# A change to a kernel

A Trainium2 kernel in raw Bass. Each change is traced through the code before it is run; then its result is given, and at the end why.

## The inputs

From the reference program:

~~~python
kernel_name = 'mk_seq_preln_d1_jaxref_r8_2951e1'
_drawn_inputs = setup_inputs
def setup_inputs(seed: int=0):
    np.random.seed(seed)
    _w = jnp.asarray
    def _L0_attn_setup():
        import jax, jax.numpy as jnp
        import numpy as np
        DIM = 128
        HEADS = 16
        DIM_HEAD = 64
        SCALE = 16.0
        EPS = 1e-05
        def layernorm(x, g):
            mean = jnp.mean(x, axis=-1, keepdims=True)
            var = jnp.var(x, axis=-1, keepdims=True)
            return (x - mean) * jax.lax.rsqrt(var + EPS) * g
        def l2norm(t):
            return t / jnp.maximum(jnp.linalg.norm(t, axis=-1, keepdims=True), 1e-12)
        key = jax.random.key(seed)
        ks = jax.random.split(key, 5)
        inner = HEADS * DIM_HEAD
        x = jax.random.normal(ks[0], (2, 256, DIM), dtype=jnp.float32)
        Wq = jax.random.normal(ks[1], (inner, DIM), dtype=jnp.float32) * 0.02
        Wkv = jax.random.normal(ks[2], (2 * DIM_HEAD, DIM), dtype=jnp.float32) * 0.02
        Wout = jax.random.normal(ks[3], (DIM, inner), dtype=jnp.float32) * 0.02
        g1 = jnp.ones((DIM,), dtype=jnp.float32)
        g2 = jnp.ones((DIM,), dtype=jnp.float32)
        return {'x': x, 'g1': g1, 'Wq': Wq, 'Wkv': Wkv, 'Wout': Wout, 'g2': g2}
    _L0_attn_in = _L0_attn_setup()
    def _L0_ffn_setup():
        import jax, jax.numpy as jnp
        import numpy as np
        import math
        N_EXP = 8
        TOP_K = 2
        CAPACITY_FACTOR = 1.25
        def _capacity(num_tokens):
            cap = math.floor(TOP_K * CAPACITY_FACTOR * num_tokens / N_EXP)
            cap += cap % 2
            return int(cap)
        key = jax.random.key(seed)
        k1, k2, k3, k4 = jax.random.split(key, 4)
        B, C, d = (4, 128, 128)
        x = jax.random.normal(k1, (B, C, d), dtype=jnp.float32)
        w_g = jax.random.normal(k2, (d, N_EXP), dtype=jnp.float32) * 0.02
        c_fc = jax.random.normal(k3, (N_EXP, d, 4 * d), dtype=jnp.float32) * 0.02
        c_proj = jax.random.normal(k4, (N_EXP, 4 * d, d), dtype=jnp.float32) * 0.02
        return {'x': x, 'w_g': w_g, 'c_fc': c_fc, 'c_proj': c_proj}
    _L0_ffn_in = _L0_ffn_setup()
    _d = {'L0_attn_x': _L0_attn_in['x'], 'L0_attn_g1': _L0_attn_in['g1'], 'L0_attn_Wq': _L0_attn_in['Wq'], 'L0_attn_Wkv': _L0_attn_in['Wkv'], 'L0_attn_Wout': _L0_attn_in['Wout'], 'L0_attn_g2': _L0_attn_in['g2'], 'L0_ffn_w_g': _L0_ffn_in['w_g'], 'L0_ffn_c_fc': _L0_ffn_in['c_fc'], 'L0_ffn_c_proj': _L0_ffn_in['c_proj']}
    _x0 = _d['L0_attn_x']
    _d['L0_attn_x'] = jax.random.normal(jax.random.fold_in(jax.random.key(seed), 1), (8, 512, 128), dtype=_x0.dtype)
    del _x0
    return _d
def setup_inputs(seed=0):
    import zlib
    import numpy as np
    out = dict(_drawn_inputs(seed))
    spreads = {'L0_attn_g1': (1.0, 0.2), 'L0_attn_g2': (1.0, 0.2)}
    factors = {}
    for name, (base, spread) in spreads.items():
        noise = np.random.default_rng([zlib.crc32(name.encode()), seed]).standard_normal(out[name].shape)
        drawn = base * np.exp(spread * noise) if base else spread * noise
        out[name] = jnp.asarray(drawn.astype(out[name].dtype))
    for name, factor in factors.items():
        out[name] = (out[name] * factor).astype(out[name].dtype)
    return out
~~~

## The kernel

This version passes the check below. Parts that the changes do not touch are left out, as marked.

~~~python
from contextlib import ExitStack
import numpy as np
import concourse.bass as bass
from concourse import mybir
ALU = mybir.AluOpType
ACT = mybir.ActivationFunctionType
F32 = mybir.dt.float32
BF16 = mybir.dt.bfloat16
F32R = mybir.dt.float32r
U32 = mybir.dt.uint32
I32 = mybir.dt.int32
AX_X = mybir.AxisListType.X
P = 128
TOPK = 2
EPS = 1e-5
SCALE = 16.0
# ... lines 17 to 34 stand in the diff
    B, N, D = x.shape
    NT = N // P
    T = B * N
    HD = wqT.shape[1]
    DH = wkvT.shape[1] // 2
    H = HD // DH
    PAIRS = H // 2
    E = w_g.shape[1]
# ... lines 43 to 47 left out
    GT = 2
# ... lines 49 to 65 left out
    with ExitStack() as ctx:
        def sb(name, shape, dt=F32):
            return ctx.enter_context(nc.sbuf_tensor(name, shape, dt))
        def ps(name, shape, dt=F32):
            return ctx.enter_context(nc.psum_tensor(name, shape, dt))
        def sem(name):
            return ctx.enter_context(nc.semaphore(name))
# ... lines 73 to 76 left out
        wo_sb = sb("wo_sb", [P, PAIRS, D])
# ... lines 78 to 81 left out
        before = sb("before", [P, P], BF16)
# ... lines 83 to 96 left out
        kv_sb = sb("kv_sb", [P, NT, 2 * DH])
# ... lines 98 to 100 left out
        k_two = sb("k_two", [P, NT, 2, DH])
        q_tok = sb("q_tok", [P, NT, HD])
        q_sq = sb("q_sq", [P, 8, N])
        q_ss = sb("q_ss", [P, 2, NT, 8])
        q_tmp = sb("q_tmp", [P, NT, 8])
        minus_half = sb("minus_half", [P, NT])
        q_unit = sb("q_unit", [P, 2, NT, 8])
# ... lines 108 to 117 stand in the diff
        yn = sb("yn", [P, NT, D])
        x1_all = sb("x1_all", [P, B * NT, D])
# ... lines 120 to 124 left out
        rows = sb("rows", [P, NT, TOPK, ROW])
        x1T = sb("x1T", [P, N])
        logits = sb("logits", [P, NT, E])
# ... lines 128 to 151 left out
        y_sb = sb("y_sb", [P, 2, GT, D])
        hT_flat = hT[:].rearrange("p a c n -> p (a c n)")
        wq_in_sb = hT_flat[:, 0:HD]
        wkv_in_sb = hT_flat[:, HD:HD + 2 * DH]
# ... lines 156 to 170 stand in the diff
            "xn_ready", "xnT_ps", "xnT_hi_ready", "xnT_ready", "kv_ps", "kv_out", "q_ps",
# ... lines 172 to 184 stand in the diff
        (xtT_ps, xtT_ready, h_ready, gelu_done, y2_ps, y2_ready, dest_ready) = [sem(n) for n in (
            "xtT_ps", "xtT_ready", "h_ready", "gelu_done", "y2_ps", "y2_ready", "dest_ready")]
        sent = [sem(f"sent{i}") for i in range(2)]
        comb_loaded = [sem(f"comb_loaded{i}") for i in range(4)]
        (comb_sum, out_ready, stored) = [sem(n) for n in ("comb_sum", "out_ready", "stored")]
        block = ctx.enter_context(nc.Block())
        def bank(job):
            return rotating[ORDER.index(job) % 2]
        def past(n):
            return max(n, 0) if isinstance(n, int) else n
# ... lines 195 to 201 left out
        def prob_block(jt, it):
            return {0: it * P, 1: 512 + (it - 1) * P, 2: 1024 + (it - 2) * P, 3: 896}[jt]
# ... lines 204 to 260 left out
        def _(pool):
# ... lines 262 to 276 left out
            def keys_norm(n):
# ... lines 278 to 280 left out
                for a in range(2):
                    last = nc.gpsimd.tensor_tensor(k_two[:, :, a, :], kv_sb[:, :, 0:DH],
# ... lines 283 to 288 left out
            def q_scale(n, half, its):
                pool.wait_ge(q_root, ROOT_STEPS * (2 * n + half + 1))
                for it in its:
                    q = q_tok[:, it, half * 512:half * 512 + 512].rearrange("p (h d) -> p h d", d=DH)
                    nc.gpsimd.tensor_tensor(q, q, q_unit[:, half, it, :].unsqueeze(2).broadcast_to([P, 8, DH]),
                                            ALU.mult).then_inc(q_normed, 1)
            def causal(b, p, s):
                pool.wait_ge(exp_done, 24 * b + 3 * p + s + 1)
                pool.sem_inc(waits_apart, 1)
                for jt, i0, n, c in score_blocks(s):
                    v = probs[:, p % 2, :, 512 * s + c:512 * s + c + P]
# ... lines 300 to 305 stand in the diff
                        pool.wait_ge(slots_ready, b + 1)
                        pool.wait_ge(x1_kept, b + 1)
# ... lines 308 to 315 left out
            pool.dma_start(dispatch_init, pad_rows[:].rearrange("p q r -> p (q r)").unsqueeze(1).broadcast_to(
# ... lines 317 to 319 left out
                q_scale(0, half, range(NT))
            def run(b, has_rows, has_next):
# ... lines 322 to 332 stand in the diff
            run(0, False, True)
            run(1, False, True)
# ... lines 335 to 340 stand in the diff
            pool.wait_ge(init_done, 16)
            def groups(m):
# ... lines 343 to 359 left out
        def _(act):
            def q_copy(n, j):
                half, it = divmod(j, NT)
                act.wait_ge(q_ps, 8 * n + j + 1)
                act.wait_ge(qT_ps, past(8 * n))
                act.wait_ge(q_summed, past(8 * n))
                src = bank(f"q{j}")
                nc.scalar.copy(q_tok[:, it, half * 512:half * 512 + 512], src[:])
                nc.scalar.activation(q_sq[:, j, :], src[:], ACT.Square).then_inc(q_squared, 1)
            def qT_copy(n, p):
                act.wait_ge(qT_ps, 8 * n + p + 1)
# ... lines 371 to 387 stand in the diff
                n = (512, 512, 256)[s]
                c = 512 * s
                slot = (p + s) % 2
                nc.scalar.activation(probs[:, p % 2, :, c:c + n], scores[slot][:, :, 0:n], ACT.Exp,
                                     scale=SCALE).then_inc(exp_done, 1)
# ... lines 393 to 424 stand in the diff
                    g = GROUPS * m + k
                    act.wait_ge(h_ready, g + 1)
                    act.wait_ge(y2_ps, past(g - 1))
# ... lines 428 to 430 left out
        def _(pe):
            def scores_step(b, p, s):
                g = 24 * b + 3 * p + s
                pe.wait_ge(exp_done, past(g - 1))
                if s == 0:
                    pe.wait_ge(qT_ready, 8 * b + p + 1)
                    if p == 0:
                        pe.wait_ge(kT_ready, b + 1)
                slot = scores[(p + s) % 2]
                for jt, i0, n, c in score_blocks(s):
                    for k_part in (kT_hi, kT_lo):
                        for head in range(2):
                            last = nc.tensor.matmul(slot[:, head, c:c + n], k_part[:, jt * P:jt * P + P],
# ... lines 444 to 480 stand in the diff
                return evacuated(before[-1], 0) if before else None
            def transposes_in(tile_of, dst):
                for it in range(NT):
                    last = nc.tensor.transpose(dst[:, it * P:it * P + P], tile_of(it), ident[:])
                return last
            def a_job(n, job, free):
                dst = bank(job)
                if free is not None:
                    pe.wait_ge(*free)
                if job == "xnT":
                    pe.wait_ge(xn_ready, n + 1)
                    transposes_in(lambda it: xn[:, it, :], dst).then_inc(xnT_ps, 1)
                elif job == "kv":
                    pe.wait_ge(xnT_ready, n + 1)
                    for it in range(NT):
                        tile = slice(it * P, it * P + P)
                        nc.tensor.matmul(dst[:, tile], xnT_hi[:, tile], wkv_hi[:], start=True, stop=False)
                        nc.tensor.matmul(dst[:, tile], xnT_hi[:, tile], wkv_lo[:], start=False, stop=False)
                        last = nc.tensor.matmul(dst[:, tile], xnT_lo[:, tile], wkv_hi[:], start=False, stop=True)
                    last.then_inc(kv_ps, 1)
                elif job == "kT":
                    pe.wait_ge(k_normed, n + 1)
                    transposes_in(lambda it: k_two[:, it].rearrange("p a d -> p (a d)"), dst).then_inc(kT_ps, 1)
                elif job.startswith("qT"):
                    p = int(job[2:])
                    pe.wait_ge(q_normed, 8 * n + (4 if p < 4 else 8))
                    transposes_in(lambda it: q_tok[:, it, p * P:p * P + P], dst).then_inc(qT_ps, 1)
                else:
                    half, it = divmod(int(job[1:]), NT)
                    tile, heads = slice(it * P, it * P + P), slice(half * 512, half * 512 + 512)
                    nc.tensor.matmul(dst[:], xnT_hi[:, tile], wq_hi[:, heads], start=True, stop=False)
# ... lines 512 to 544 stand in the diff
            pe.wait_ge(consts_ready, 2)
            for job in FIRST_ORDER:
                if job == "kv":
                    pe.wait_ge(w_split, 2)
                a_job(0, job, first_bank_user(job))
            pe.wait_ge(wo_in, 16)
            pe.wait_ge(wg_in, 16)
            def run(b, has_prev, has_next):
                for p in range(PAIRS):
                    pb, pp = (b, p - 1) if p >= 1 else (b - 1, 7)
                    has_values = p >= 1 or has_prev
                    def jobs(place):
                        if has_next and p in A_JOBS:
                            for job in A_JOBS[p][place]:
                                a_job(b + 1, job, bank_user(job, b, has_prev, has_next))
# ... lines 560 to 605 stand in the diff
                if r == 0:
                    pe.wait_ge(xt_loaded[u], 16 * (m + 1))
                pe.wait_ge(xtT_ready, past(GROUPS * m + k - 1))
                for i in range(GT):
                    last = nc.tensor.transpose(banks[k % 2][:, i * P:i * P + P], xt[u][:, GT * r + i, 0:D], ident[:])
                last.then_inc(xtT_ps, 1)
            def up(m, k):
# ... lines 613 to 618 left out
                for c in range(FC):
                    last = nc.tensor.matmul(h_ps[k % 2][:, c, :], fc_sb[u][:, c * P:c * P + P], xtT[:, k % 2, :],
                                            start=True, stop=True)
                last.then_inc(h_ready, 1)
            def down(m, k):
# ... lines 624 to 627 left out
                for i in range(GT):
                    for c in range(FC):
                        last = nc.tensor.matmul(pv[k % 2][:, i * P:i * P + P], hT[:, k % 2, c, i * P:i * P + P],
# ... lines 631 to 634 left out
            def groups(m):
                first = isinstance(m, int) and m == 0
# ... lines 637 to 651 left out
        def _(dve):
# ... lines 653 to 672 left out
            def moments(src, stats, mv, var, rstd, tmp, step, at, gain=1.0, guard=EPS):
                for it in range(NT):
                    last = v.bn_stats(stats[:, it, :], src[:, it, :])
# ... lines 676 to 678 left out
                for it in range(NT):
                    last = v.bn_aggr(mv[:, it, :], stats[:, it, :])
# ... lines 681 to 685 left out
            def normalise(src, dst, mv, rstd, done):
                for it in range(NT):
                    last = v.tensor_scalar(dst(it), src[:, it, :], mv[:, it, 0:1], rstd[:, it:it + 1],
# ... lines 689 to 695 left out
            def a_job(n, job):
                if job == "xnT":
                    dve.wait_ge(xnT_ps, n + 1)
                    dve.wait_ge(q_ps, past(8 * n))
                    v.tensor_scalar(xnT_hi[:], bank(job)[:], g1_col[:, 0:1], None, ALU.mult).then_inc(xnT_hi_ready, 1)
                    dve.wait_ge(xnT_hi_ready, n + 1)
# ... lines 702 to 715 stand in the diff
                    p = int(job[2:])
                    dve.wait_ge(qT_hi_ready, 8 * n + p + 1)
                    v.tensor_tensor(qT[DH:P, p, 0, :], bank(job)[0:DH, :], qT[0:DH, p, 0, :].bitcast(F32), ALU.subtract)
                    v.tensor_tensor(qT[0:DH, p, 1, :], bank(job)[DH:P, :], qT[DH:P, p, 1, :].bitcast(F32),
                                    ALU.subtract).then_inc(qT_ready, 1)
            def key_sums(n):
                dve.wait_ge(kv_out, n + 1)
                v.tensor_tensor(k_sq[:], kv_sb[:, :, 0:DH], kv_sb[:, :, 0:DH], ALU.mult).then_inc(k_step, 1)
                dve.wait_ge(k_step, 2 * n + 1)
                v.tensor_reduce(k_ss[:], k_sq[:], AX_X, ALU.add).then_inc(k_step, 1)
                dve.wait_ge(k_step, 2 * n + 2)
                v.tensor_scalar(k_ss[:], k_ss[:], TINY_K, None, ALU.max).then_inc(k_guarded, 1)
            def q_sums(n, js):
                for j in js:
                    half, it = divmod(j, NT)
                    dve.wait_ge(q_squared, 8 * n + j + 1)
                    v.tensor_reduce(q_ss[:, half, it, :], q_sq[:, j, :].rearrange("p (h d) -> p h d", d=DH),
                                    AX_X, ALU.add).then_inc(q_summed, 1)
                    if it == NT - 1:
# ... lines 735 to 737 left out
                        dve.wait_ge(q_normed, past(8 * n + NT * (half - 1)))
                        flat = [a.rearrange("p t h -> p (t h)") for a in (q_ss[:, half], q_unit[:, half], q_tmp[:])]
# ... lines 740 to 760 stand in the diff
                dve.wait_ge(x1_kept, past(b))
                normalise(y_tok, lambda it: yn[:, it, :], c_mv, c_rstd, y_normed)
                dve.wait_ge(y_normed, b + 1)
                v.tensor_tensor(yn[:], yn[:], g2_row[:].unsqueeze(1).broadcast_to([P, NT, D]),
                                ALU.mult).then_inc(y_scaled, 1)
                dve.wait_ge(y_scaled, b + 1)
                v.tensor_tensor(yn[:], yn[:], x_res[:], ALU.add).then_inc(x1_ready, 1)
            def x1_moments(b):
                dve.wait_ge(x1_ready, b + 1)
                moments(yn, c_stats, c_mv, c_var, c_rstd, c_tmp, c_step, C_STEPS * b + MOMENT_STEPS)
# ... lines 771 to 782 stand in the diff
                for k in range(TOPK):
                    src = logits if k == 0 else lg_rest
                    v.tensor_reduce(top[:, k, :], src[:], AX_X, ALU.max).then_inc(r_step, 1)
                    dve.wait_ge(r_step, at + 6 * k + 1)
                    v.tensor_tensor(eq[:], src[:], top[:, k, :].unsqueeze(2).broadcast_to([P, NT, E]),
                                    ALU.is_equal).then_inc(r_step, 1)
                    dve.wait_ge(r_step, at + 6 * k + 2)
                    v.tensor_tensor(eq[:], eq[:], e_down[:], ALU.mult).then_inc(r_step, 1)
# ... lines 791 to 793 left out
                    last = v.tensor_tensor(mask[:, :, k, :], e_down[:],
# ... lines 795 to 804 left out
                v.tensor_scalar(den[:], gap_exp[:], 1.0, None, ALU.add).then_inc(r_step, 1)
                dve.wait_ge(r_step, at + 11)
                v.reciprocal(w1[:], den[:]).then_inc(r_step, 1)
                dve.wait_ge(r_step, at + 12)
                v.tensor_tensor(rows[:, :, 1, D], gap_exp[:], w1[:], ALU.mult)
                v.tensor_copy(rows[:, :, 0, D], w1[:])
            def ranks_out(b):
                dve.wait_ge(rank_ps, b + 1)
# ... lines 813 to 825 stand in the diff
                v.tensor_tensor(rank[:].rearrange("p t k e -> p t (k e)"), rank[:].rearrange("p t k e -> p t (k e)"),
                                mask[:].rearrange("p t k e -> p t (k e)"), ALU.mult).then_inc(rank_step, 1)
                dve.wait_ge(rank_step, at + 2)
                dve.wait_ge(rank_out, b + 2)
                v.tensor_tensor(first_sel[:], mask[:, :, 1, :],
                                count[:, 0, :].unsqueeze(1).broadcast_to([P, NT, E]), ALU.mult).then_inc(rank_step, 1)
                dve.wait_ge(rank_step, at + 3)
# ... lines 833 to 845 left out
                v.tensor_scalar(slot_f[:, :, 0], slot_f[:, :, 0], float(E * CAP), None, ALU.add)
                v.tensor_scalar(slot_f[:, :, 1], slot_f[:, :, 1], float(E * CAP + CAP - 1), None, ALU.add).then_inc(rank_step, 1)
                dve.wait_ge(rank_step, at + 7)
                v.tensor_tensor(slot_f[:], slot_f[:], over[:], ALU.add).then_inc(rank_step, 1)
                dve.wait_ge(rank_step, at + 8)
                v.tensor_copy(slot_u[:], slot_f[:]).then_inc(slots_ready, 1)
            v.memset(zero_rows[:], 0.0).then_inc(memset_ready, 1)
# ... lines 853 to 859 stand in the diff
            dve.wait_ge(consts_ready, 2)
# ... lines 861 to 876 left out
            def run(b, has_prev, has_next):
                for p in range(PAIRS):
                    pb, pp = (b, p - 1) if p >= 1 else (b - 1, 7)
                    has_values = p >= 1 or has_prev
                    def jobs(place):
                        if has_next and p in A_JOBS:
                            for job in A_JOBS[p][place]:
# ... lines 884 to 938 stand in the diff
            slots(b)
# ... lines 940 to 952 left out
            def weigh(m, k):
# ... lines 954 to 957 left out
                for i in range(GT):
                    t = GT * r + i
                    last = v.tensor_scalar(y_sb[:, k % 2, i, :], pv[k % 2][:, i * P:i * P + P],
# ... lines 961 to 963 left out
            def groups(m):
                first = isinstance(m, int) and m == 0
# ... lines 966 to 1007 left out
~~~

## The check

Each version is built for the chip and then run in the instruction-level simulator with its race detector on. The run must end, and the outputs must be finite and agree with the reference within bounds. A version can fail by a data race, a semaphore race, a deadlock, NaN or inf, wrong values, a read of memory that it has not written, or a refusal by the build. The simulator fills memory that was never written with NaN and refuses most reads of bytes that still belong to an earlier tile. The race detector takes semaphore waits and drains, with what follows from them, as order. Queue order serves between TensorE's matmuls and transposes, except in the row-tile case below; on another engine it does not order a compute instruction's write after an earlier compute instruction's read, whatever the distance. It also counts as data races, when nothing orders them, two engines on one PSUM bank and 32-partition quadrant, reads included; two matmuls from different row tiles of one tiling mode into one bank and quadrant; and two Pool instructions in which different Q7 cores both read or both write the same 16 partitions, the cores being counted from each operand's start partition. A wait on an engine's compute instruction covers its earlier compute instructions. Most reads of SBUF or PSUM bytes last written under another tensor's name are refused, padding included.

## Change 1, to the kernel above

~~~diff
--- before.py
+++ after.py
@@ -17,18 +17,19 @@
 CAPACITY_FACTOR = 1.25
 A_JOBS = {
     0: [[], [], ["xnT"]],
-    1: [["kv"], ["q0"], ["q1"]],
-    2: [["q2"], ["q3"], ["q4"]],
-    3: [["q5"], ["q6"], ["q7"]],
-    4: [[], ["qT0"], ["qT1"]],
+    1: [["kv"], [], ["q0"]],
+    2: [["q1"], ["q2"], ["q3"]],
+    3: [["q4"], ["q5"], ["q6"]],
+    4: [["q7"], ["qT0"], ["qT1"]],
     5: [["qT2"], ["qT3"], []],
     6: [[], ["qT4"], ["qT5"]],
     7: [["qT6"], ["kT"], ["qT7"]],
 }
-Q_SUMS = {2: [0, 1, 2], 3: [3, 4], 4: [5, 6], 5: [7]}
+Q_SUMS = {2: [0, 1], 3: [2, 3], 4: [4, 5, 6], 5: [7]}
 Q_SCALES = {3: (0, {1: [0], 2: [1]}), 4: (0, {0: [2], 1: [3]}), 5: (1, {1: [0], 2: [1]}), 6: (1, {0: [2], 1: [3]})}
-ORDER = ["oT6", "xnT", "oT7", "kv", "q0", "q1", "q2", "q3", "q4", "oT0", "q5", "q6", "oT1", "q7", "oT2", "qT0", "qT1",
-         "oT3", "qT2", "qT3", "oT4", "x1T", "qT4", "qT5", "oT5", "qT6", "kT", "qT7"]
+ORDER = ["xnT", "y0", "y1", "kv", "q0", "q1", "q2", "q3", "q4", "q5", "q6", "x1T", "q7", "qT0", "qT1",
+         "logits", "qT2", "qT3", "ranks", "qT4", "qT5", "qT6", "kT", "qT7"]
+OF_LAST = ("y0", "y1", "x1T", "logits", "ranks")
 FIRST_ORDER = ["xnT", "kv"] + [f"q{j}" for j in range(8)] + [f"qT{p}" for p in range(7)] + ["kT", "qT7"]
 ROOT_STEPS = 8
 def build(nc, x, g1, wqT, wkvT, woT, g2, w_g, c_fc, c_proj, out):
@@ -108,10 +109,10 @@
         kT_hi = sb("kT_hi", [P, N], F32R)
         kT_lo = sb("kT_lo", [P, N], F32R)
         qT = sb("qT", [P, PAIRS, 2, N], F32R)
-        v_one = sb("v_one", [P, NT, DH + 1])
+        v_ones = sb("v_ones", [P, NT, 3 * DH])
+        sums = sb("sums", [P, N])
+        den_inv = sb("den_inv", [P, N])
         probs = sb("probs", [P, 2, 2, 1280])
-        rsum = sb("rsum", [P, 2, NT])
-        o_tok = sb("o_tok", [P, 2, NT, 2 * DH])
         oT = sb("oT", [P, PAIRS, N])
         x_res = sb("x_res", [P, NT, D])
         y_tok = sb("y_tok", [P, NT, D])
@@ -156,15 +157,13 @@
         scores = [ps(f"scores{i}", [P, 2, 512]) for i in range(2)]
         pv = [ps(f"pv{i}", [P, 512]) for i in range(2)]
         rotating = [ps(f"rotating{i}", [P, 512]) for i in range(2)]
-        pv_v = [t[:, 0:NT * (DH + 1)].rearrange("p (t d) -> p t d", t=NT) for t in pv]
-        y_cols, lg_cols, rank_cols = slice(384, 384 + D), slice(384, 384 + NT * E), slice(384, 384 + (NT + 1) * TOPK * E)
         h_ps = [t[:].rearrange("p a (c n) -> p (a c) n", n=GT * P) for t in scores]
         (wq_in, wkv_in, wo_in, wg_in, g_in, init_done, x_loaded, xres_loaded,
          consts_ready, pool_const, memset_ready) = [sem(n) for n in (
             "wq_in", "wkv_in", "wo_in", "wg_in", "g_in", "init_done", "x_loaded", "xres_loaded",
             "consts_ready", "pool_const", "memset_ready")]
-        (scores_ready, exp_done, masked, pv_ready, o_normed) = [sem(n) for n in (
-            "scores_ready", "exp_done", "masked", "pv_ready", "o_normed")]
+        (scores_ready, exp_done, masked, pv_ready, pv_out, den_ready, o_normed) = [sem(n) for n in (
+            "scores_ready", "exp_done", "masked", "pv_ready", "pv_out", "den_ready", "o_normed")]
         (xn_ready, xnT_ps, xnT_hi_ready, xnT_ready, kv_ps, kv_out, q_ps, q_squared,
          q_summed, q_guarded, q_root, q_normed, k_guarded, k_root, k_normed, kT_ps, kT_hi_ready, kT_ready, qT_ps, qT_hi_ready, qT_ready,
          v_ready, w_hi_ready, w_split) = [sem(n) for n in (
@@ -172,13 +171,13 @@
             "q_squared", "q_summed", "q_guarded", "q_root", "q_normed", "k_guarded", "k_root", "k_normed", "kT_ps",
             "kT_hi_ready", "kT_ready",
             "qT_ps", "qT_hi_ready", "qT_ready", "v_ready", "w_hi_ready", "w_split")]
-        (oT_ps, oT_ready, y_ps, y_copied, y_normed, y_scaled, x1_ready, x1_kept, rows_ready, x1T_ps, x1T_ready, lg_ps,
+        (y_ps, y_copied, y_normed, y_scaled, x1_ready, x1_kept, rows_ready, x1T_ps, x1T_ready, lg_ps,
          lg_ready, gap_ready, gap_exp_ready, mask_ready, rank_ps, rank_out, slots_ready, dispatched) = [sem(n) for n in (
-            "oT_ps", "oT_ready", "y_ps", "y_copied", "y_normed", "y_scaled", "x1_ready", "x1_kept", "rows_ready", "x1T_ps",
+            "y_ps", "y_copied", "y_normed", "y_scaled", "x1_ready", "x1_kept", "rows_ready", "x1T_ps",
             "x1T_ready", "lg_ps", "lg_ready", "gap_ready", "gap_exp_ready", "mask_ready", "rank_ps", "rank_out",
             "slots_ready", "dispatched")]
-        (ln_step, k_step, rs_step, c_step, r_step, rank_step) = [sem(n) for n in (
-            "ln_step", "k_step", "rs_step", "c_step", "r_step", "rank_step")]
+        (ln_step, k_step, c_step, r_step, rank_step) = [sem(n) for n in (
+            "ln_step", "k_step", "c_step", "r_step", "rank_step")]
         waits_apart = sem("waits_apart")
         w_loaded = [sem(f"w_loaded{u}") for u in range(2)]
         xt_loaded = [sem(f"xt_loaded{u}") for u in range(2)]
@@ -300,6 +299,11 @@
                     last = nc.gpsimd.affine_select(out=v, in_=v, compare_op=ALU.is_ge, fill=0.0, base=0,
                                                    pattern=[[0, 2], [1, P]], channel_multiplier=-1)
                 last.then_inc(masked, 1)
+            def divide(b, p):
+                pool.wait_ge(den_ready, 16 * b + 2 * p + 2)
+                if p == 0:
+                    pool.wait_ge(y_ps, past(2 * b))
+                nc.gpsimd.tensor_tensor(oT[:, p, :], sums[:], den_inv[:], ALU.mult).then_inc(o_normed, 1)
             def dispatch_rows(b, parts):
                 for i in parts:
                     if i == 0:
@@ -322,11 +326,13 @@
                 for p in range(PAIRS):
                     for s in range(3):
                         causal(b, p, s)
+                        if s == 2 and (p > 0 or not (isinstance(b, int) and b == 0)):
+                            divide(*((b, p - 1) if p > 0 else (b - 1, 7)))
                         if has_next and p == 2 and s == 2:
                             keys_norm(b + 1)
                         if has_next and p in Q_SCALES and s in Q_SCALES[p][1]:
                             q_scale(b + 1, Q_SCALES[p][0], Q_SCALES[p][1][s])
-                        if p == 6 and s == 1 and not (isinstance(b, int) and b == 0):
+                        if p == 5 and s == 0 and not (isinstance(b, int) and b == 0):
                             keep_x1(b - 1)
                         if has_rows and 3 * p + s < TOPK * NT:
                             dispatch_rows(b - 2, [3 * p + s])
@@ -335,6 +341,7 @@
             with pool.Fori(2, B - 1) as b:
                 run(b, True, True)
             run(B - 1, True, False)
+            divide(B - 1, 7)
             dispatch_rows(B - 2, range(TOPK * NT))
             keep_x1(B - 1)
             dispatch_rows(B - 1, range(TOPK * NT))
@@ -371,17 +378,40 @@
                 src = bank(f"qT{p}")
                 nc.scalar.copy(qT[0:DH, p, 0, :], src[0:DH, :])
                 nc.scalar.copy(qT[DH:P, p, 1, :], src[DH:P, :]).then_inc(qT_hi_ready, 1)
-            def oT_copy(b, p):
-                act.wait_ge(oT_ps, 8 * b + p + 1)
-                if p == 0:
-                    act.wait_ge(y_ps, past(NT * b))
-                nc.scalar.copy(oT[:, p, :], bank(f"oT{p}")[:]).then_inc(oT_ready, 1)
+            def kv_copy(n):
+                act.wait_ge(kv_ps, n + 1)
+                act.wait_ge(k_normed, past(n))
+                act.wait_ge(v_ready, past(n))
+                nc.scalar.copy(kv_sb[:].rearrange("p t d -> p (t d)"), bank("kv")[:]).then_inc(kv_out, 1)
+            def kT_copy(n):
+                act.wait_ge(kT_ps, n + 1)
+                act.wait_ge(scores_ready, past(24 * n))
+                nc.scalar.copy(kT_hi[:], bank("kT")[:]).then_inc(kT_hi_ready, 1)
+            def y_copy(b, i):
+                act.wait_ge(y_ps, 2 * b + i + 1)
+                nc.scalar.copy(y_tok[:, 2 * i:2 * i + 2, :].rearrange("p t d -> p (t d)"),
+                               bank(f"y{i}")[:, 0:2 * D]).then_inc(y_copied, 1)
+            def values_out(b, p, head):
+                h = 16 * b + 2 * p + head
+                act.wait_ge(pv_ready, h + 1)
+                act.wait_ge(o_normed, past(8 * b + p))
+                own = slice(head * DH, head * DH + DH)
+                nc.scalar.copy(sums[own, :], pv[head][own, :]).then_inc(pv_out, 1)
+            def x1T_copy(b):
+                act.wait_ge(x1T_ps, b + 1)
+                nc.scalar.copy(x1T[:], bank("x1T")[:]).then_inc(x1T_ready, 1)
+            def a_job(n, job):
+                if job == "kv":
+                    kv_copy(n)
+                elif job == "kT":
+                    kT_copy(n)
+                elif job.startswith("qT"):
+                    qT_copy(n, int(job[2:]))
+                elif job.startswith("q"):
+                    q_copy(n, int(job[1:]))
             def jobs(n, p, place):
                 for job in A_JOBS[p][place] if p in A_JOBS else []:
-                    if job.startswith("qT"):
-                        qT_copy(n, int(job[2:]))
-                    elif job.startswith("q"):
-                        q_copy(n, int(job[1:]))
+                    a_job(n, job)
             def exp(b, p, s):
                 act.wait_ge(scores_ready, 24 * b + 3 * p + s + 1)
                 act.wait_ge(pv_ready, past(16 * b + 2 * (p - 1)))
@@ -393,32 +423,39 @@
             def gap_exponential(b):
                 act.wait_ge(gap_ready, b + 1)
                 nc.scalar.activation(gap_exp[:], gap[:], ACT.Exp).then_inc(gap_exp_ready, 1)
-            for j in range(8):
-                q_copy(0, j)
-            for p in range(PAIRS):
-                qT_copy(0, p)
+            for job in FIRST_ORDER:
+                a_job(0, job)
             def run(b, has_prev, has_next):
                 for p in range(PAIRS):
+                    pb, pp = (b, p - 1) if p >= 1 else (b - 1, 7)
+                    has_values = p >= 1 or has_prev
                     exp(b, p, 0)
+                    if p == 1 and has_prev:
+                        y_copy(b - 1, 0)
                     exp(b, p, 1)
-                    if p < 2 and has_prev:
-                        oT_copy(b - 1, p + 6)
-                    if p >= 3:
-                        oT_copy(b, 0 if p == 3 else p - 2)
+                    if p == 1 and has_prev:
+                        y_copy(b - 1, 1)
+                    if has_values:
+                        values_out(pb, pp, 0)
+                    if p == 4 and has_prev:
+                        x1T_copy(b - 1)
                     if has_next:
                         jobs(b + 1, p, 0)
                     exp(b, p, 2)
                     if has_next:
                         jobs(b + 1, p, 1)
-                    if p == 3:
-                        oT_copy(b, 1)
+                    if has_values:
+                        values_out(pb, pp, 1)
                     if has_next:
                         jobs(b + 1, p, 2)
-                    if p == 6 and has_prev:
+                    if p == 5 and has_prev:
                         gap_exponential(b - 1)
             batches(act, run)
-            oT_copy(B - 1, 6)
-            oT_copy(B - 1, 7)
+            for head in range(2):
+                values_out(B - 1, 7, head)
+            for i in range(2):
+                y_copy(B - 1, i)
+            x1T_copy(B - 1)
             gap_exponential(B - 1)
             def groups(m):
                 for k in range(GROUPS):
@@ -444,37 +481,32 @@
                                                     qT[:, p, head, i0:i0 + n], start=(k_part is kT_hi),
                                                     stop=(k_part is kT_lo))
                 last.then_inc(scores_ready, 1)
-            def values(b, p, head, extra=None):
-                h = 16 * b + 2 * p + head
-                pe.wait_ge(o_normed, past(h - 1))
-                if extra is not None:
-                    extra()
+            def values(b, p, head):
+                pe.wait_ge(den_ready, past(16 * b + 2 * p + head - 1))
                 pe.wait_ge(masked, 24 * b + 3 * p + 3)
                 if p == 0:
                     pe.wait_ge(v_ready, b + 1)
-                for it in range(NT):
-                    for jt in range(it + 1):
-                        c = prob_block(jt, it)
-                        last = nc.tensor.matmul(pv_v[head][:, it, :], probs[:, p % 2, head, c:c + P],
-                                                v_one[:, jt, :], start=(jt == 0), stop=(jt == it))
+                sides = slice(DH, 3 * DH) if head == 0 else slice(0, 2 * DH)
+                for jt in range(NT):
+                    c = prob_block(jt, jt)
+                    n = N - jt * P
+                    last = nc.tensor.matmul(pv[head][:, jt * P:N], v_ones[:, jt, sides],
+                                            probs[:, p % 2, head, c:c + n], start=(jt == 0), stop=(jt == NT - 1))
                 last.then_inc(pv_ready, 1)
             def evacuated(job, n):
-                for name, done in (("oT", oT_ready), ("qT", qT_ready), ("x1T", x1T_ready), ("xnT", xnT_ready),
-                                   ("kv", kv_out), ("kT", kT_ready), ("q", q_squared)):
+                for name, done, per_batch in (
+                        ("qT", qT_ready, 8), ("q", q_squared, 8), ("y", y_copied, 2), ("x1T", x1T_ready, 1),
+                        ("xnT", xnT_ready, 1), ("kv", kv_out, 1), ("kT", kT_ready, 1), ("logits", lg_ready, 1),
+                        ("ranks", rank_out, 1)):
                     if job.startswith(name):
-                        of_eight = name in ("oT", "qT", "q")
-                        return done, (8 * n + int(job[len(name):]) + 1 if of_eight else n + 1)
-            def batch_of(job, b):
-                return b - 1 if job in ("oT6", "oT7", "x1T") else b if job.startswith("oT") else b + 1
+                        i = int(job[len(name):]) if per_batch > 1 else 0
+                        first = 1 if name == "ranks" else 0
+                        return done, per_batch * n + i + 1 + first
             def bank_user(job, b, has_prev, has_next):
                 at = ORDER.index(job)
                 for other in reversed(ORDER[at % 2:at:2]):
-                    if other in ("oT6", "oT7", "x1T"):
-                        there = has_prev
-                    else:
-                        there = other.startswith("oT") or has_next
-                    if there:
-                        return evacuated(other, batch_of(other, b))
+                    if has_prev if other in OF_LAST else has_next:
+                        return evacuated(other, b - 1 if other in OF_LAST else b + 1)
                 return evacuated(ORDER[-2 + at % 2], b)
             def first_bank_user(job):
                 before = [o for o in FIRST_ORDER[:FIRST_ORDER.index(job)] if bank(o) is bank(job)]
@@ -512,33 +544,34 @@
                     nc.tensor.matmul(dst[:], xnT_hi[:, tile], wq_lo[:, heads], start=False, stop=False)
                     nc.tensor.matmul(dst[:], xnT_lo[:, tile], wq_hi[:, heads],
                                      start=False, stop=True).then_inc(q_ps, 1)
-            def o_transposes(b, p, free):
-                pe.wait_ge(o_normed, 16 * b + 2 * p + 2)
+            def out_projection(b, i, free):
+                pe.wait_ge(o_normed, 8 * b + 8)
                 pe.wait_ge(*free)
-                transposes_in(lambda it: o_tok[:, p % 2, it, :], bank(f"oT{p}")).then_inc(oT_ps, 1)
-            def out_projection(b, it):
-                pe.wait_ge(oT_ready, 8 * b + 8)
-                for c in range(PAIRS):
-                    last = nc.tensor.matmul(pv[(it + 1) % 2][:, y_cols], oT[:, c, it * P:it * P + P],
-                                            wo_sb[:, c, :], start=(c == 0), stop=(c == PAIRS - 1))
+                for t in range(2):
+                    it = 2 * i + t
+                    for c in range(PAIRS):
+                        last = nc.tensor.matmul(bank(f"y{i}")[:, t * D:t * D + D], oT[:, c, it * P:it * P + P],
+                                                wo_sb[:, c, :], start=(c == 0), stop=(c == PAIRS - 1))
                 last.then_inc(y_ps, 1)
             def x1_transposes(b, free):
                 pe.wait_ge(rows_ready, b + 1)
                 pe.wait_ge(*free)
                 transposes_in(lambda it: rows[:, it, 0, 0:D], bank("x1T")).then_inc(x1T_ps, 1)
-            def router(b):
+            def router(b, free):
                 pe.wait_ge(x1T_ready, b + 1)
+                pe.wait_ge(*free)
                 for it in range(NT):
-                    last = nc.tensor.matmul(pv[1][:, 384 + it * E:384 + it * E + E], x1T[:, it * P:it * P + P],
+                    last = nc.tensor.matmul(bank("logits")[:, it * E:it * E + E], x1T[:, it * P:it * P + P],
                                             wg_sb[:], start=True, stop=True)
                 last.then_inc(lg_ps, 1)
-            def ranks(b):
+            def ranks(b, free):
                 pe.wait_ge(mask_ready, b + 1)
+                pe.wait_ge(*free)
                 W2 = TOPK * E
                 m = mask[:].rearrange("p t k e -> p t (k e)")
                 for it in range(NT + 1):
                     for jt in range(min(it + 1, NT)):
-                        last = nc.tensor.matmul(pv[1][:, 384 + it * W2:384 + it * W2 + W2],
+                        last = nc.tensor.matmul(bank("ranks")[:, it * W2:it * W2 + W2],
                                                 before[:] if jt == it else ones[:], m[:, jt, :],
                                                 start=(jt == 0), stop=(jt == min(it, NT - 1)))
                 last.then_inc(rank_ps, 1)
@@ -560,46 +593,34 @@
                     def free(job):
                         return bank_user(job, b, has_prev, has_next)
                     scores_step(b, p, 0)
-                    if p < 2 and has_prev:
-                        o_transposes(b - 1, p + 6, free(f"oT{p + 6}"))
-                    if p >= 4:
-                        o_transposes(b, p - 2, free(f"oT{p - 2}"))
+                    if p == 1 and has_prev:
+                        out_projection(b - 1, 0, free("y0"))
                     scores_step(b, p, 1)
+                    if p == 1 and has_prev:
+                        out_projection(b - 1, 1, free("y1"))
                     if has_values:
-                        project = has_prev and p in (2, 3)
-                        values(pb, pp, 0, (lambda: out_projection(b - 1, 2 * p - 3)) if project else None)
-                    if p == 3:
-                        o_transposes(b, 0, free("oT0"))
+                        values(pb, pp, 0)
+                    if p == 4 and has_prev:
+                        x1_transposes(b - 1, free("x1T"))
+                    if p == 5 and has_prev:
+                        router(b - 1, free("logits"))
                     if p == 6 and has_prev:
-                        x1_transposes(b - 1, free("x1T"))
+                        ranks(b - 1, free("ranks"))
                     jobs(0)
                     scores_step(b, p, 2)
                     jobs(1)
                     if has_values:
-                        extra = None
-                        if has_prev:
-                            extra = {1: lambda: out_projection(b - 1, 0), 2: lambda: out_projection(b - 1, 2),
-                                     6: lambda: router(b - 1), 7: lambda: ranks(b - 1)}.get(p)
-                        values(pb, pp, 1, extra)
-                    if p == 3:
-                        o_transposes(b, 1, free("oT1"))
+                        values(pb, pp, 1)
                     jobs(2)
             batches(pe, run)
             b = B - 1
-            o_transposes(b, 6, evacuated("oT5", b))
             values(b, 7, 0)
             values(b, 7, 1)
-            o_transposes(b, 7, evacuated("oT6", b))
-            for it in range(NT):
-                if it < 2:
-                    pe.wait_ge(o_normed, 16 * b + 16)
-                else:
-                    pe.wait_ge(y_copied, NT * b + it - 1)
-                out_projection(b, it)
-            x1_transposes(b, evacuated("oT7", b))
-            pe.wait_ge(y_copied, NT * b + NT)
-            router(b)
-            ranks(b)
+            out_projection(b, 0, evacuated("ranks", b - 1))
+            out_projection(b, 1, evacuated("ranks", b - 1))
+            x1_transposes(b, evacuated("y1", b))
+            router(b, evacuated("y1", b))
+            ranks(b, evacuated("logits", b))
             banks = rotating
             def transposes(m, k):
                 u, r = divmod(k, GR)
@@ -702,14 +723,7 @@
                     v.scalar_tensor_tensor(out=xnT_lo[:], in0=bank(job)[:], scalar=g1_col[:, 0:1],
                                            in1=xnT_hi[:].bitcast(F32), op0=ALU.mult,
                                            op1=ALU.subtract).then_inc(xnT_ready, 1)
-                elif job == "kv":
-                    dve.wait_ge(kv_ps, n + 1)
-                    dve.wait_ge(kT_ps, past(n))
-                    v.tensor_copy(kv_sb[:].rearrange("p t d -> p (t d)"), bank(job)[:]).then_inc(kv_out, 1)
                 elif job == "kT":
-                    dve.wait_ge(kT_ps, n + 1)
-                    dve.wait_ge(scores_ready, past(24 * n))
-                    v.tensor_copy(kT_hi[:], bank(job)[:]).then_inc(kT_hi_ready, 1)
                     dve.wait_ge(kT_hi_ready, n + 1)
                     v.tensor_tensor(kT_lo[:], bank(job)[:], kT_hi[:].bitcast(F32), ALU.subtract).then_inc(kT_ready, 1)
                 elif job.startswith("qT"):
@@ -740,21 +754,16 @@
                         inverse_root(*flat, q_root, ROOT_STEPS * (2 * n + half))
             def values_in(b):
                 dve.wait_ge(pv_ready, past(16 * b))
-                v.tensor_copy(v_one[:, :, 0:DH], kv_sb[:, :, DH:2 * DH]).then_inc(v_ready, 1)
+                v.tensor_copy(v_ones[:, :, DH:2 * DH], kv_sb[:, :, DH:2 * DH]).then_inc(v_ready, 1)
             def o_norm(b, p, head):
                 h = 16 * b + 2 * p + head
-                dve.wait_ge(pv_ready, h + 1)
-                dve.wait_ge(oT_ps, past(8 * b + p - 1))
-                v.reciprocal(rsum[:, head, :].unsqueeze(2), pv_v[head][:, :, DH:DH + 1]).then_inc(rs_step, 1)
-                dve.wait_ge(rs_step, h + 1)
-                v.tensor_tensor(o_tok[:, p % 2, :, head * DH:head * DH + DH], pv_v[head][:, :, 0:DH],
-                                rsum[:, head, :].unsqueeze(2).broadcast_to([P, NT, DH]), ALU.mult).then_inc(o_normed, 1)
-            def y_copy(b, it):
-                dve.wait_ge(y_ps, NT * b + it + 1)
-                v.tensor_copy(y_tok[:, it, :], pv[(it + 1) % 2][:, y_cols]).then_inc(y_copied, 1)
+                dve.wait_ge(pv_out, h + 1)
+                dve.wait_ge(o_normed, past(8 * b + p))
+                own, other = slice(head * DH, head * DH + DH), slice(DH - head * DH, 2 * DH - head * DH)
+                v.reciprocal(den_inv[own, :], pv[head][other, :]).then_inc(den_ready, 1)
             C_STEPS = 2 * MOMENT_STEPS
             def y_moments(b):
-                dve.wait_ge(y_copied, NT * b + NT)
+                dve.wait_ge(y_copied, 2 * b + 2)
                 moments(y_tok, c_stats, c_mv, c_var, c_rstd, c_tmp, c_step, C_STEPS * b)
             def x1_from_y(b):
                 dve.wait_ge(xres_loaded, 16 * (b + 1))
@@ -771,12 +780,9 @@
             def x1_norms(b):
                 dve.wait_ge(dispatched, PADS + 128 * b)
                 normalise(yn, lambda it: rows[:, it, 0, 0:D], c_mv, c_rstd, rows_ready)
-            def x1T_copy(b):
-                dve.wait_ge(x1T_ps, b + 1)
-                v.tensor_copy(x1T[:], bank("x1T")[:]).then_inc(x1T_ready, 1)
             def logits_out(b):
                 dve.wait_ge(lg_ps, b + 1)
-                v.tensor_copy(logits[:].rearrange("p t e -> p (t e)"), pv[1][:, lg_cols]).then_inc(lg_ready, 1)
+                v.tensor_copy(logits[:].rearrange("p t e -> p (t e)"), bank("logits")[:, 0:NT * E]).then_inc(lg_ready, 1)
             def choose(b):
                 at = 12 * b
                 dve.wait_ge(lg_ready, b + 1)
@@ -813,13 +819,13 @@
                 at = 8 * b
                 W2 = TOPK * E
                 v.tensor_tensor(rank[:].rearrange("p t k e -> p t (k e)"),
-                                pv[1][:, rank_cols].rearrange("p (t w) -> p t w", t=NT + 1)[:, 0:NT, :],
+                                bank("ranks")[:, 0:(NT + 1) * W2].rearrange("p (t w) -> p t w", t=NT + 1)[:, 0:NT, :],
                                 count[:].rearrange("p k e -> p (k e)").unsqueeze(1).broadcast_to([P, NT, W2]), ALU.add)
                 v.tensor_scalar(rows[:, :, 0, D + 1], token_id[:], 0.0, None, ALU.add)
                 v.tensor_scalar(rows[:, :, 1, D + 1], token_id[:], float(T), None, ALU.add).then_inc(rank_step, 1)
                 dve.wait_ge(rank_step, at + 1)
                 v.tensor_tensor(count[:].rearrange("p k e -> p (k e)"), count[:].rearrange("p k e -> p (k e)"),
-                                pv[1][:, 384 + NT * W2:384 + NT * W2 + W2], ALU.add).then_inc(rank_out, 1)
+                                bank("ranks")[:, NT * W2:NT * W2 + W2], ALU.add).then_inc(rank_out, 1)
             def slots(b):
                 at = 8 * b
                 v.tensor_scalar(token_id[:], token_id[:], float(N), None, ALU.add)
@@ -853,7 +859,7 @@
             v.memset(pad_rows[:, :, 0:D + 1], 0.0).then_inc(memset_ready, 1)
             v.memset(pad_rows[:, :, D + 1:ROW], FAR).then_inc(memset_ready, 1)
             v.memset(count[:], 0.0).then_inc(rank_out, 1)
-            v.memset(v_one[:, :, DH:DH + 1], 1.0).then_inc(memset_ready, 1)
+            v.memset(v_ones[:], 1.0).then_inc(memset_ready, 1)
             dve.wait_ge(memset_ready, 4)
             dve.wait_ge(rank_out, 1)
             dve.wait_ge(g_in, 32)
@@ -884,55 +890,43 @@
                                 a_job(b + 1, job)
                     if p == 0 and has_next:
                         input_norms(b + 1)
-                    if has_prev and p == 6:
+                    if p == 4 and has_prev:
                         x1_norms(b - 1)
-                    if has_prev and p in (2, 3):
-                        dve.wait_ge(pv_ready, 16 * pb + 2 * pp + 1)
-                        y_copy(b - 1, 2 * p - 3)
                     if has_values:
                         o_norm(pb, pp, 0)
-                    if has_prev and p == 6:
-                        x1T_copy(b - 1)
+                    if p == 5 and has_prev:
+                        logits_out(b - 1)
+                    if p == 6 and has_prev:
+                        ranks_out(b - 1)
                     jobs(0)
+                    if p == 1 and has_next:
+                        key_sums(b + 1)
+                    if p == 2 and has_prev:
+                        y_moments(b - 1)
                     if has_next:
                         q_sums(b + 1, Q_SUMS.get(p, []))
-                    if has_prev and p == 4:
-                        x1_from_y(b - 1)
                     jobs(1)
-                    if has_prev and p in (1, 2, 6, 7):
-                        dve.wait_ge(pv_ready, 16 * pb + 2 * pp + 2)
-                    if has_prev and p in (1, 2):
-                        y_copy(b - 1, 2 * p - 2)
-                    if has_prev and p == 6:
-                        logits_out(b - 1)
-                    if has_prev and p == 7:
-                        ranks_out(b - 1)
                     if has_values:
                         o_norm(pb, pp, 1)
                     if p == 0:
                         values_in(b)
-                    if p == 1 and has_next:
-                        key_sums(b + 1)
-                    if has_prev and p == 3:
-                        y_moments(b - 1)
-                    if has_prev and p == 5:
+                    if p == 2 and has_prev:
+                        x1_from_y(b - 1)
+                    if p == 3 and has_prev:
                         x1_moments(b - 1)
-                    if has_prev and p == 6:
+                    if p == 5 and has_prev:
                         choose(b - 1)
                     jobs(2)
-                    if has_prev and p == 7:
+                    if p == 6 and has_prev:
                         slots(b - 1)
             batches(dve, run)
             b = B - 1
             o_norm(b, 7, 0)
             o_norm(b, 7, 1)
-            for it in range(NT):
-                y_copy(b, it)
             y_moments(b)
             x1_from_y(b)
             x1_moments(b)
             x1_norms(b)
-            x1T_copy(b)
             logits_out(b)
             choose(b)
             ranks_out(b)
~~~

### Trace

1. Hunks in order.
- Tables: `q0`..`q7` move one place later; `Q_SUMS` shifts; `ORDER` drops the oT jobs, adds `y0`, `y1`, `logits`, `ranks`.
- SBUF: `v_ones`, `sums`, `den_inv` replace `v_one`, `rsum`, `o_tok`.
- `pv_v` and the column slices go; `pv_out`, `den_ready` come.
- `oT_ps`, `oT_ready`, `rs_step` go.
- Pool: `divide` writes `oT`, increments `o_normed`.
- Pool `run`: `divide` at s=2, `keep_x1` at p=5; then a final `divide`.
- ScalarE gains `kv_copy`, `kT_copy`, `y_copy`, `values_out`, `x1T_copy`, and a new schedule.
- TensorE: `values` transposed; `evacuated`, `bank_user` rewritten; projection, router, ranks use `rotating`; new schedule.
- VectorE: kv, kT-hi, y, x1T copies go; `o_norm` is one reciprocal; `logits_out`, `ranks_out` read `bank(...)`; memset of `v_ones`; new schedule.

2. Arithmetic. P=128, N=512, NT=4, DH=64. `prob_block(jt, jt)` gives 0, 512, 1024, 896 with n = 512, 384, 256, 128: the union of the blocks that `prob_block(jt, it)` names for it ≥ jt. `start=(jt == 0)` covers the whole bank. The Trainium skill, "PSUM — Partial Sum Buffer", states that a later matmul without `first_mm` adds where the bit is set, so jt=1..3 accumulate. Head 0 takes columns 64:192 = [V, ones]: sums on partitions 0:64, denominators on 64:128. Head 1 takes 0:128 = [ones, V], the mirror. `own` and `other` are 0:64/64:128 for head 0 and swapped for head 1. `oT[:, p, :]` keeps partition = head·64+d, which `wo_sb[:, c, :]` expects. `v.memset(v_ones[:], 1.0)` writes every byte before `dve.wait_ge(memset_ready, 4)`; the printed increments number four.

3. Legality. `divide` on Pool touches SBUF only, all three operands from partition 0. The reciprocal has one PSUM input and an SBUF output in another quadrant. The refusal that the Trainium skill, "VectorE: DVE Perf Modes", names compares SBUF inputs, of which this has none. Outputs are at most 512 fp32 columns. In the y bank group t=0 ends before t=1 starts, and `start` clears bits, not data. SBUF growth is 3072+4096−1040−32−4096 = 2000 bytes; the total cannot be formed from the printed lines.

4. `pv[head]`, h = 16b+2p+head. Can ScalarE, VectorE and TensorE meet on a bank? The chain is `pv_ready` h+1 → copy → `pv_out` h+1 → reciprocal → `den_ready` h+1. `values` waits `den_ready` ≥ h−1, the reciprocal of h−2, same bank. For h=0,1 the value is 0; h=2 needs 1; h=127 needs 126. The three are serial per bank.

5. `sums`, `den_inv`, `oT`. Both writers wait `o_normed` ≥ 8b+p, the previous `divide`: (0,0) needs 0, (1,0) needs 8, (7,7) needs 63. `divide` waits `den_ready` ≥ 16b+2p+2, which follows `pv_out` for both heads, so all 128 partitions are written. `oT` reuse: `divide(b,0)` waits `y_ps` ≥ 2b, both projections of b−1, and later divides stand behind that wait. The projection waits `o_normed` ≥ 8b+8, all eight pairs.

6. Rotating banks. Even indices (`rotating[0]`): xnT, y1, q0, q2, q4, q6, q7, qT1, qT2, ranks, qT5, kT. Odd: y0, kv, q1, q3, q5, x1T, qT0, logits, qT3, qT4, qT6, qT7. TensorE issues p0: xnT; p1: y0, y1, kv, q0; p2: q1–q3; p3: q4–q6; p4: x1T, q7, qT0, qT1; p5: logits, qT2, qT3; p6: ranks, qT4, qT5; p7: qT6, kT, qT7, which equals `ORDER`. Run 0: kv falls back to qT7 of batch 0, `qT_ready` ≥ 8. Run 7: y0 waits qT7, y1 waits `kT_ready` ≥ 8, x1T and ranks fall back to y0 and y1, logits to x1T. For ranks, `rank_out` holds 1 from the memset, so n+2 is right. Epilogue: `rank_out` ≥ 8 follows `logits_out(6)` on VectorE and frees both banks; x1T waits `y_copied` ≥ 16; `router` waits `x1T_ready`. The expert `transposes` reuse `rotating[0]` after `xt_loaded`; the lines that tie that load to the dispatch are left out, and the dispatch waits `slots_ready`, which follows `rank_out`.

7. Waits that left with removed blocks.
- `kT_ps` in kv: `kv_sb` is now guarded by `k_normed` ≥ n and `v_ready` ≥ n. Is `k_two` still safe from `keys_norm(n)`? `kv_ps` n+1 is a TensorE instruction later than kT of n−1, and it leads to `kv_out` and `k_guarded`; the waits of `keys_norm` are left out.
- `values_in(b)` reads `kv_sb` behind `dve.wait_ge(kv_out, n + 1)` in `key_sums`; the prologue call for batch 0 is left out.
- `scores_ready` ≥ 24n moved to `kT_copy`; `kT_lo` inherits it through `kT_hi_ready`.
- `y_tok` is now written by ScalarE. Are VectorE's reads of batch b−1 over? `y_ps` ← `o_normed` 8b+8 ← `den_ready` 16b+16, a VectorE instruction after `x1_from_y(b-1)` and `x1_norms(b-1)`. The same chain through `y_copied` protects `c_mv` in `y_moments`.
- `x1T`: `x1T_ps` b+1 follows `router(b-1)` on TensorE. `logits`: `lg_ps` ← `x1T_ready` ← `rows_ready`, later than the previous `choose`.

8. Is there a cycle? Run b, p=1: `y_copy` needs the projection, which needs `divide(b-1,7)` at Pool (0, s=2), which needs `o_norm(b-1,7,1)` at VectorE p=0; all are p=0 work. `values_out(b,p-1,0)` at step p needs the divide of step p−1. `q_sums` at p=2 needs q1 (p=2, place 0); at p=3 q3 (p=2); at p=5 q7 (p=4). `q_scale` at (3, s=1) and (5, s=1) waits on those roots, and VectorE reaches them after head 0 of the same step, which needs only Pool's previous step. qT0 needs `q_normed` 8n+4 from Pool (4, s=1), qT4 needs 8n+8 from (6, s=1). `x1_norms(b-1)` at p=4 needs the dispatches issued at p≤2. `choose` and `gap_exponential` both close p=5, ahead of `ranks` at p=6. The epilogue runs values, `values_out`, `o_norm`, `divide(7,7)`, projection in a line. The loads behind `xres_loaded` and the body of `keep_x1` are left out. Every printed wait points backwards.

9. Semaphores. `pv_out`, `y_copied`, `kv_out`, `kT_hi_ready`, `x1T_ready` are raised by ScalarE alone, `den_ready` by VectorE, `o_normed` by Pool, so each wait value belongs to one instruction.

10. Weighing. No fault follows from the printed lines. What remains open is the SBUF total, the unprinted sync and prologue code, and the order of the first expert transpose. The riskiest new access is the overwrite of the single-buffered `sums` and `den_inv` against Pool's read, closed by `wait_ge(o_normed, past(8 * b + p))` on both writers. The version is expected to pass.

Verdict before the run: it passes the check (chance of passing: 80 in 100).

### Result

The version passed the check.

## Why change 1 passed

A near version failed with a data race:

~~~text
RaceCondition: Serialization hazard (Pool instruction with Q7 core 4 reading SBUF partitions 64-79 then Pool instruction with Q7 core 0 reading SBUF partitions 64-79): the earlier instruction is Pool instruction #36 and engine Pool is only synchronized with Pool instructions through #31 when the current instruction issues; two Q7 cores both reading, or both writing, the same 16 SBUF partitions at the same time can corrupt data and hang the Pool engine (seen on trn2 hardware). Make the Pool engine wait for the earlier instruction's completion before it issues the current one.
Earlier instruction:
[cut]
~~~

From that version to this one (the hunks that bear on the fault; 6 others are left out):

~~~diff
--- before.py
+++ after.py
@@ -300,10 +300,9 @@
                                                    pattern=[[0, 2], [1, P]], channel_multiplier=-1)
                 last.then_inc(masked, 1)
-            def divide(b, p, head):
-                pool.wait_ge(den_ready, 16 * b + 2 * p + head + 1)
-                if p == 0 and head == 0:
+            def divide(b, p):
+                pool.wait_ge(den_ready, 16 * b + 2 * p + 2)
+                if p == 0:
                     pool.wait_ge(y_ps, past(2 * b))
-                own = slice(head * DH, head * DH + DH)
-                nc.gpsimd.tensor_tensor(oT[own, p, :], sums[own, head, :], den_inv[own, :], ALU.mult).then_inc(o_normed, 1)
+                nc.gpsimd.tensor_tensor(oT[:, p, :], sums[:], den_inv[:], ALU.mult).then_inc(o_normed, 1)
             def dispatch_rows(b, parts):
                 for i in parts:
@@ -328,6 +327,6 @@
                     for s in range(3):
                         causal(b, p, s)
-                        if s >= 1 and (p > 0 or not (isinstance(b, int) and b == 0)):
-                            divide(*((b, p - 1) if p > 0 else (b - 1, 7)), s - 1)
+                        if s == 2 and (p > 0 or not (isinstance(b, int) and b == 0)):
+                            divide(*((b, p - 1) if p > 0 else (b - 1, 7)))
                         if has_next and p == 2 and s == 2:
                             keys_norm(b + 1)
~~~

The weakest place is the new Pool instruction `divide`, issued straight after `causal(b, p, 2)` with no wait on that call's `masked` increment. It holds because `nc.gpsimd.tensor_tensor(oT[:, p, :], sums[:], den_inv[:], ALU.mult)` starts all three operands at partition 0. The rule comes from the check and the message: two unordered Pool instructions race when different Q7 cores both read or both write the same 16 partitions, with cores counted from each operand's start partition. From partition 0, partitions 64-79 fall to core 4, as in `causal`.

The near version divided per head on `own`. Head 1 starts at partition 64, which puts core 0 on 64-79, as the message reports. The message is cut before the pair. The later instruction is likely the head-1 `divide` at s = 2, the earlier one likely an `affine_select` of `causal`. The `den_ready` wait reaches `masked` only for the previous pair. One call at `s == 2`, waiting for 16b+2p+2, covers both heads.

The message says its hazard was seen on trn2; no chip run of either version is shown.

The trace in hindsight. The forecast was right. Step 3 held the deciding fact, "all three operands from partition 0", but used it for legality and never tested `divide` against `causal`, its Pool neighbour, under the Q7 rule. Step 10 ranked the reuse of `sums` and `den_inv` as riskiest instead; its closing wait is real. The 2000 bytes, the bank parities and the wait values 126, 63, 8 and 16 recount correctly. Steps 3, 6, 7 and 8 rested partly on left-out lines: the SBUF total, the first expert transpose, the waits of `keys_norm`, the prologue, `xres_loaded` and `keep_x1`. The pass settles these for the build and the simulator only.

To carry over. When a change adds a Pool instruction, compare the start partition of each operand with those of its unordered Pool neighbours. An operand starting at partition 64 beside one starting at 0 that also covers partitions 64-79, both read or both written, needs a wait that covers the earlier instruction or an explicit drain, even on different tensors.
